# A change to a kernel

A Trainium2 kernel in raw Bass. Each change is traced through the code before it is run; then its result is given, and at the end why.

## The reference

~~~python
import numpy as np
import jax
import jax.numpy as jnp
def _softmax(x, axis=-1):
    return jax.nn.softmax(x, axis=axis)
def _gelu(x):
    return jax.nn.gelu(x, approximate=True)
def _silu(x):
    return jax.nn.silu(x)
def _sigmoid(x):
    return jax.nn.sigmoid(x)
def _layernorm(x, axis=-1, eps=1e-05):
    m = jnp.mean(x, axis=axis, keepdims=True)
    v = jnp.var(x, axis=axis, keepdims=True)
    return (x - m) / jnp.sqrt(v + eps)
def _scatter_add(tgt, idx, src, axis=0):
    return tgt.at[idx].add(src)
def _segment_sum(src, seg, n):
    return jax.ops.segment_sum(src, seg, n)
kernel_name = 'mk_rec_standalone_d1_rec_r8_242de6'
def setup_inputs(seed: int=0):
    np.random.seed(seed)
    _w = jnp.asarray
    def _rec_inputs():
        import jax
        import jax.numpy as jnp
        _rk = jax.random.key(seed)
        r_x = -0.000718957 + 1.00057 * jax.random.normal(jax.random.fold_in(_rk, 1), (512, 40, 32), jnp.float32)
        return r_x
    r_x = _rec_inputs()
    def _L0_rec_setup():
        import jax, jax.numpy as jnp
        import numpy as np
        B, F0, D = (256, 40, 32)
        LAYER0, LAYER1 = (128, 128)
        key = jax.random.key(seed)
        k1, k2, k3 = jax.random.split(key, 3)
        x = jax.random.normal(k1, (B, F0, D), dtype=jnp.float32)
        W0 = jax.random.normal(k2, (F0, F0, LAYER0), dtype=jnp.float32) * 0.05
        b0 = jnp.zeros((LAYER0,), dtype=jnp.float32)
        W1 = jax.random.normal(k3, (F0, LAYER0 // 2, LAYER1), dtype=jnp.float32) * 0.05
        b1 = jnp.zeros((LAYER1,), dtype=jnp.float32)
        return {'x': x, 'W0': W0, 'b0': b0, 'W1': W1, 'b1': b1}
    _L0_rec_all = _L0_rec_setup()
    _L0_rec_in = {k: v for k, v in _L0_rec_all.items() if k in ('W0', 'b0', 'W1', 'b1')}
    del _L0_rec_all
    return {'r_x': r_x, 'L0_rec_W0': _L0_rec_in['W0'], 'L0_rec_b0': _L0_rec_in['b0'], 'L0_rec_W1': _L0_rec_in['W1'], 'L0_rec_b1': _L0_rec_in['b1']}
def reference(r_x, L0_rec_W0, L0_rec_b0, L0_rec_W1, L0_rec_b1):
    import jax
    import jax.numpy as jnp
    def _L0_rec_ref(x, W0, b0, W1, b1):
        import jax, jax.numpy as jnp
        import numpy as np
        B, F0, D = (256, 40, 32)
        LAYER0, LAYER1 = (128, 128)
        h0 = jax.nn.relu(jnp.einsum('bid,bjd,ijs->bsd', x, x, W0) + b0[None, :, None])
        half = LAYER0 // 2
        next_hidden, direct0 = (h0[:, :half, :], h0[:, half:, :])
        direct1 = jax.nn.relu(jnp.einsum('bid,bjd,ijs->bsd', x, next_hidden, W1) + b1[None, :, None])
        result = jnp.concatenate([direct0, direct1], axis=1)
        return jnp.sum(result, axis=-1)
    y = _L0_rec_ref(r_x, L0_rec_W0, L0_rec_b0, L0_rec_W1, L0_rec_b1)
    return y
_drawn_inputs = setup_inputs
def setup_inputs(seed=0):
    import zlib
    import numpy as np
    out = dict(_drawn_inputs(seed))
    spreads = {'L0_rec_b0': (0.0, 0.312), 'L0_rec_b1': (0.0, 0.1)}
    factors = {}
    for name, (base, spread) in spreads.items():
        noise = np.random.default_rng([zlib.crc32(name.encode()), seed]).standard_normal(out[name].shape)
        drawn = base * np.exp(spread * noise) if base else spread * noise
        out[name] = jnp.asarray(drawn.astype(out[name].dtype))
    for name, factor in factors.items():
        out[name] = (out[name] * factor).astype(out[name].dtype)
    return out
~~~

## The kernel

This version passes the check below.

~~~python
from contextlib import ExitStack
import numpy as np
import concourse.bass as bass
from concourse import mybir
B, F, D = 512, 40, 32
S0, S1 = 128, 128
HALF = S0 // 2
N = B * D
NC = 512
CHUNKS = N // NC
BC = NC // D
XR = 2 * F
ROT = 128 // F
K0 = ROT * F
T0 = (F // 2 + 1) // ROT
K1 = 128
T1 = F * HALF // K1
T = T0 + T1
POOL, DVE, NATIVE = "pool", "dve", "native"
LAG = 6
RING = 3
BC_SLOTS, PROD_SLOTS, HI_SLOTS, LO_SLOTS = 3, 6, 14, 7
def _0(i, mode=DVE):
    return (0, tuple(t for t in (2 * i, 2 * i + 1) if t < T0), mode, 2 if i < 2 else 1)
def _1(i, mode=POOL):
    return (1, (2 * i, 2 * i + 1), mode, 0)
FULL = [_0(2), _1(0), _1(1), _0(3), _1(2), _1(3), _1(4), _1(5), _0(0), _1(6), _1(7), _0(1), _1(8), _1(9)]
PLACES = len(FULL)
def only(ahead, modes={}):
    return [p[:2] + (modes.get(p[3], p[2]), p[3]) if p[3] in ahead else None for p in FULL]
PHASES = {
    "pre": only((2,), {2: NATIVE}),
    "first": only((1, 2), {1: NATIVE}),
    "full": FULL,
    "late": only((0, 1)),
    "last": only((0,)),
}
PHASE_OF = {-2: "pre", -1: "first", CHUNKS - 2: "late", CHUNKS - 1: "last"}
WAYS = (POOL, DVE, NATIVE)
def phase_of(c):
    return PHASE_OF.get(c, "full") if isinstance(c, int) else "full"
def counted(phase, k, ways):
    return sum(p is not None and p[2] in ways for p in PHASES[phase][:k])
def done(c, k=PLACES, ways=WAYS):
    if isinstance(c, int):
        return sum(counted(phase_of(b), PLACES, ways) for b in range(-2, c)) + counted(phase_of(c), k, ways)
    before = counted("pre", PLACES, ways) + counted("first", PLACES, ways) + counted("full", k, ways)
    return counted("full", PLACES, ways) * c + before
def slot(u, k, slots):
    return ((1 + u) % RING * PLACES + k) % slots
def last_user(c, k, slots, ways):
    while True:
        k -= slots
        if k < 0:
            c, k = c - 1, k + PLACES
        if isinstance(c, int) and c < -2:
            return None
        pair = PHASES[phase_of(c)][k]
        if pair is not None and pair[2] in ways:
            return c, k, pair[2]
def rows_of(layer):
    return K1 if layer else K0
def sel_tables():
    sel = np.zeros((XR, T, 128), np.float32)
    for half in range(2):
        for t in range(T0):
            for p in range(K0):
                sel[2 * ((p // ROT + ROT * t + p % ROT) % F) + half, t, p] = 1
        for t in range(T1):
            for p in range(K1):
                sel[2 * (2 * t + p // HALF) + half, T0 + t, p] = 1
    p = np.arange(128)
    flags = np.stack([p % 2 == 1, p % ROT > 0, p % ROT < ROT - 1], 1).astype(np.float32)
    return sel, flags
def build(nc, xT, w0_ij, w0_ji, w1, b0, b1, sel_dram, flags_dram, yT):
    f32, f32r = mybir.dt.float32, mybir.dt.float32r
    ALU, ACT = mybir.AluOpType, mybir.ActivationFunctionType
    AX = mybir.AxisListType.X
    with ExitStack() as ctx:
        def sb(name, shape, dt=f32):
            return ctx.enter_context(nc.sbuf_tensor(name, shape, dt))
        def ps(name, shape):
            return ctx.enter_context(nc.psum_tensor(name, shape, f32))
        def sem(name):
            return ctx.enter_context(nc.semaphore(name))
        w = sb("w", [128, T, S0])
        w_hi = sb("w_hi", [128, T, S0], f32r)
        w_lo = sb("w_lo", [128, T, S0], f32r)
        sel = sb("sel", [XR, T, 128], f32r)
        flags = sb("flags", [128, 3])
        bias0 = sb("bias0", [128, 1])
        bias0h = sb("bias0h", [128, 1])
        bias1 = sb("bias1", [128, 1])
        x_rows = sb("x_rows", [XR, RING, NC])
        x_cut = sb("x_cut", [XR, NC], f32r)
        x_half = sb("x_half", [XR, RING, NC], f32r)
        x_left = sb("x_left", [128, RING, NC])
        h = sb("h", [128, RING, NC])
        direct0 = sb("direct0", [128, RING, NC])
        direct1 = sb("direct1", [128, RING, NC])
        prod = sb("prod", [128, PROD_SLOTS, 2, NC])
        prod_hi = sb("prod_hi", [128, HI_SLOTS, 2, NC], f32r)
        prod_lo = sb("prod_lo", [128, LO_SLOTS, 2, NC], f32r)
        y0 = sb("y0", [128, B])
        y1 = sb("y1", [128, B])
        flat = prod[:].rearrange("p s e n -> p (s e n)")
        sel_in = flat[:XR, :T * 128].rearrange("p (t s) -> p t s", s=128)
        w0_back = flat[:, T * 128:(T + T0) * 128].rearrange("p (t s) -> p t s", s=S0)
        bc = ps("bc", [128, BC_SLOTS, 2, NC])
        acc0 = ps("acc0", [128, NC])
        acc1 = ps("acc1", [128, NC])
        sel_loaded, w0_loaded, w1_loaded, bias_loaded = sem("sel_loaded"), sem("w0_loaded"), sem("w1_loaded"), sem("bias_loaded")
        x_rows_loaded = [sem(f"x_rows_loaded{i}") for i in range(RING)]
        x_left_loaded = [sem(f"x_left_loaded{i}") for i in range(RING)]
        sel_ready = sem("sel_ready")
        w0_summed, w0_hi_ready, w0_ready = sem("w0_summed"), sem("w0_hi_ready"), sem("w0_ready")
        w1_hi_ready, w1_ready = sem("w1_hi_ready"), sem("w1_ready")
        x_cut_ready = sem("x_cut_ready")
        x_half_ready = sem("x_half_ready")
        bc_ready = sem("bc_ready")
        prod_ready = sem("prod_ready")
        hi_ready = sem("hi_ready")
        pool_lo_ready = sem("pool_lo_ready")
        dve_lo_ready = sem("dve_lo_ready")
        pair_done = sem("pair_done")
        h_ready = sem("h_ready")
        direct0_ready = sem("direct0_ready")
        direct1_ready = sem("direct1_ready")
        y_ready = sem("y_ready")
        y_stored = sem("y_stored")
        block = ctx.enter_context(nc.Block())
        def turns(engine, turn):
            turn(-2, -3, 0)
            turn(-1, -2, 0)
            turn(0, -1, 0)
            loops = (CHUNKS - 3) // RING
            with engine.Fori(0, loops) as it:
                for u in range(RING):
                    turn(it * RING + (1 + u), u, it)
            for c in range(1 + RING * loops, CHUNKS):
                turn(c, (c - 1) % RING, (c - 1) // RING)
        def ring(u, ahead=0):
            return (1 + u + ahead) % RING
        def filling(u, it, ahead):
            return it + ((1 + u + ahead) // RING + 1)
        def has_layer0(c):
            return not isinstance(c, int) or -1 <= c < CHUNKS - 1
        def has_before(c):
            return not isinstance(c, int) or c >= 1
        def makes_x(c):
            return not isinstance(c, int) or -1 <= c < CHUNKS - 3
        def wait_halves_free(engine, c, k, slots):
            user = last_user(c, k, slots, (POOL, DVE))
            if user is not None:
                engine.wait_ge(pair_done, done(user[0], user[1] + 1))
        @block.sync
        def _(sp):
            def load_chunk(c, i):
                x_of = xT[:, bass.ds(c * NC, NC)].unsqueeze(1)
                sp.dma_start(x_rows[:, i, :], x_of.broadcast_to([F, 2, NC])).then_inc(x_rows_loaded[i], 16)
                sp.dma_start(x_left[:K0, i, :], x_of.broadcast_to([F, ROT, NC])).then_inc(x_left_loaded[i], 16)
            sp.dma_start(sel_in, sel_dram).then_inc(sel_loaded, 16)
            for c in range(RING):
                load_chunk(c, c)
            def refill(c, i):
                sp.wait_ge(x_half_ready, c - (RING - 1))
                sp.wait_ge(prod_ready, done(c - (RING + 1)))
                load_chunk(c, i)
            loops = (CHUNKS - RING - 1) // RING
            refill(RING, 0)
            with sp.Fori(0, loops) as it:
                for u in range(RING):
                    refill(it * RING + (RING + 1 + u), (1 + u) % RING)
            for c in range(RING + 1 + RING * loops, CHUNKS):
                refill(c, c % RING)
            sp.wait_ge(y_ready, 1)
            sp.dma_start(yT[:HALF, :], y0[HALF:, :]).then_inc(y_stored, 16)
            sp.dma_start(yT[HALF:, :], y1[:]).then_inc(y_stored, 16)
            sp.wait_ge(y_stored, 32)
        @block.gpsimd
        def _(pool):
            def halve(c, i):
                pool.wait_ge(x_cut_ready, c + 1)
                nc.gpsimd.tensor_tensor(x_half[:, i, :], x_rows[:, i, :], x_cut[:].bitcast(f32),
                                        ALU.subtract).then_inc(x_half_ready, 1)
            halve(0, 0)
            halve(1, 1)
            def turn(c, u, it):
                for k, pair in enumerate(PHASES[phase_of(c)]):
                    if pair is not None and pair[2] == POOL:
                        p, hi, lo = slot(u, k, PROD_SLOTS), slot(u, k, HI_SLOTS), slot(u, k, LO_SLOTS)
                        pool.wait_ge(hi_ready, done(c, k + 1, (POOL, DVE)))
                        wait_halves_free(pool, c, k, LO_SLOTS)
                        nc.gpsimd.tensor_tensor(prod_lo[:, lo], prod[:, p], prod_hi[:, hi].bitcast(f32),
                                                ALU.subtract).then_inc(pool_lo_ready, 1)
                    if k == X_AT and makes_x(c):
                        if has_before(c) or c == 0:
                            pool.wait_ge(bc_ready, done(c))
                        halve(c + 3, ring(u, 3))
            turns(pool, turn)
        @block.scalar
        def _(act):
            act.dma_start(w[:K0, :T0, :], w0_ij).then_inc(w0_loaded, 16)
            act.dma_start(w0_back[:K0], w0_ji).then_inc(w0_loaded, 16)
            act.dma_start(flags[:], flags_dram).then_inc(bias_loaded, 16)
            act.dma_start(bias0[:], b0).then_inc(bias_loaded, 16)
            act.dma_start(bias0h[:HALF], b0[:HALF]).then_inc(bias_loaded, 16)
            act.dma_start(bias0h[HALF:], b0[:HALF]).then_inc(bias_loaded, 16)
            act.dma_start(bias1[:], b1).then_inc(bias_loaded, 16)
            act.dma_start(w[:, T0:, :], w1).then_inc(w1_loaded, 16)
            def cut(c, i, times):
                act.wait_ge(x_rows_loaded[i], times * 16)
                if not isinstance(c, int) or c > 0:
                    act.wait_ge(x_half_ready, c)
                nc.scalar.activation(x_cut[:], x_rows[:, i, :], ACT.Copy, scale=flags[:XR, 0:1]).then_inc(x_cut_ready, 1)
            act.wait_ge(bias_loaded, 80)
            cut(0, 0, 1)
            act.wait_ge(sel_loaded, 16)
            nc.scalar.copy(sel[:], sel_in).then_inc(sel_ready, 1)
            act.wait_ge(w0_summed, 1)
            nc.scalar.copy(w_hi[:K0, :T0, :], w[:K0, :T0, :]).then_inc(w0_hi_ready, 1)
            cut(1, 1, 1)
            def read_acc0(c, i, pairs):
                act.wait_ge(pair_done, pairs)
                nc.scalar.activation(h[:HALF, i, :], acc0[:HALF, :], ACT.Relu, bias=bias0h[:HALF])
                nc.scalar.activation(h[HALF:, i, :], acc0[:HALF, :], ACT.Relu, bias=bias0h[HALF:]).then_inc(h_ready, 1)
                nc.scalar.activation(direct0[HALF:, i, :], acc0[HALF:, :], ACT.Relu, bias=bias0[HALF:]).then_inc(direct0_ready, 1)
            def read_acc1(c, i):
                act.wait_ge(pair_done, done(c))
                nc.scalar.activation(direct1[:, i, :], acc1[:], ACT.Relu, bias=bias1[:]).then_inc(direct1_ready, 1)
            def turn(c, u, it):
                for k, pair in enumerate(PHASES[phase_of(c)]):
                    if pair is not None and pair[2] != NATIVE:
                        layer, tiles, mode, ahead = pair
                        rows, nt, hi = rows_of(layer), len(tiles), slot(u, k, HI_SLOTS)
                        act.wait_ge(prod_ready, done(c, k + 1))
                        wait_halves_free(act, c, k, HI_SLOTS)
                        of = bc[:rows, slot(u, k, BC_SLOTS), :nt, :] if mode == DVE else prod[:rows, slot(u, k, PROD_SLOTS), :nt, :]
                        nc.scalar.copy(prod_hi[:rows, hi, :nt, :], of).then_inc(hi_ready, 1)
                    if k == ACC1_AT and has_before(c):
                        read_acc1(c - 1, ring(u, -1))
                    if k == ACC0_AT and has_layer0(c):
                        read_acc0(c + 1, ring(u, 1), done(c, LAYER0_END))
                    if k == X_AT and makes_x(c):
                        cut(c + 3, ring(u, 3), filling(u, it, 3))
                if isinstance(c, int) and c == -1:
                    act.wait_ge(w1_loaded, 16)
                    nc.scalar.copy(w_hi[:, T0:, :], w[:, T0:, :]).then_inc(w1_hi_ready, 1)
                if isinstance(c, int) and c == CHUNKS - 1:
                    read_acc1(c, ring(u))
            turns(act, turn)
        @block.vector
        def _(dve):
            dve.wait_ge(w0_loaded, 32)
            dve.wait_ge(bias_loaded, 80)
            for t, flag in ((0, 1), (T0 - 1, 2)):
                nc.vector.scalar_tensor_tensor(w[:K0, t, :], w0_back[:K0, t, :], flags[:K0, flag:flag + 1],
                                               w[:K0, t, :], ALU.mult, ALU.add)
            nc.vector.tensor_tensor(w[:K0, 1:T0 - 1, :], w[:K0, 1:T0 - 1, :], w0_back[:K0, 1:T0 - 1, :],
                                    ALU.add).then_inc(w0_summed, 1)
            dve.wait_ge(w0_hi_ready, 1)
            nc.vector.tensor_tensor(w_lo[:K0, :T0, :], w[:K0, :T0, :], w_hi[:K0, :T0, :].bitcast(f32),
                                    ALU.subtract).then_inc(w0_ready, 1)
            def reduce0(c, i):
                dve.wait_ge(direct0_ready, c + 1)
                nc.vector.tensor_reduce(y0[HALF:, bass.ds(c * BC, BC)],
                                        direct0[HALF:, i, :].rearrange("p (b d) -> p b d", d=D), AX, ALU.add)
            def reduce1(c, i):
                dve.wait_ge(direct1_ready, c + 1)
                return nc.vector.tensor_reduce(y1[:, bass.ds(c * BC, BC)],
                                               direct1[:, i, :].rearrange("p (b d) -> p b d", d=D), AX, ALU.add)
            def low(c, u, k, tiles):
                nt, hi, lo = len(tiles), slot(u, k, HI_SLOTS), slot(u, k, LO_SLOTS)
                dve.wait_ge(hi_ready, done(c, k + 1, (POOL, DVE)))
                wait_halves_free(dve, c, k, LO_SLOTS)
                nc.vector.tensor_tensor(prod_lo[:K0, lo, :nt, :], bc[:K0, slot(u, k, BC_SLOTS), :nt, :],
                                        prod_hi[:K0, hi, :nt, :].bitcast(f32), ALU.subtract).then_inc(dve_lo_ready, 1)
            def turn(c, u, it):
                places = PHASES[phase_of(c)]
                owed = None
                for k, pair in enumerate(places):
                    if pair is not None:
                        layer, tiles, mode, ahead = pair
                        rows, nt, i = rows_of(layer), len(tiles), ring(u, ahead)
                        b, p = slot(u, k, BC_SLOTS), slot(u, k, PROD_SLOTS)
                        dve.wait_ge(bc_ready, done(c, k + 1))
                        if layer == 0 and tiles[0] == 0:
                            dve.wait_ge(x_left_loaded[i], filling(u, it, ahead) * 16)
                        if layer == 1 and tiles[0] == 0:
                            dve.wait_ge(h_ready, c + 1)
                        if mode != DVE:
                            user = last_user(c, k, PROD_SLOTS, (POOL, NATIVE))
                            if user is not None and user[2] == POOL:
                                dve.wait_ge(pool_lo_ready, done(user[0], user[1] + 1, (POOL,)))
                            elif user is not None:
                                dve.wait_ge(pair_done, done(user[0], user[1] + 1))
                        fixed = (h if layer else x_left)[:rows, i, :].unsqueeze(1).broadcast_to([rows, nt, NC])
                        to = bc[:rows, b, :nt, :] if mode == DVE else prod[:rows, p, :nt, :]
                        nc.vector.tensor_tensor(to, bc[:rows, b, :nt, :], fixed, ALU.mult).then_inc(prod_ready, 1)
                        if mode == DVE:
                            owed = k
                    if owed is not None and (owed < k or k + 1 == PLACES or places[k + 1] is None):
                        low(c, u, owed, places[owed][1])
                        owed = None
                    if k == REDUCE0_AT and has_layer0(c):
                        reduce0(c + 1, ring(u, 1))
                    if k == REDUCE1_AT and has_before(c):
                        reduce1(c - 1, ring(u, -1))
                if isinstance(c, int) and c == -1:
                    dve.wait_ge(w1_hi_ready, 1)
                    nc.vector.tensor_tensor(w_lo[:, T0:, :], w[:, T0:, :], w_hi[:, T0:, :].bitcast(f32),
                                            ALU.subtract).then_inc(w1_ready, 1)
                if isinstance(c, int) and c == CHUNKS - 1:
                    reduce1(c, ring(u)).then_inc(y_ready, 1)
            turns(dve, turn)
        @block.tensor
        def _(pe):
            def broadcast(c, u, k):
                pair = PHASES[phase_of(c)][k]
                if pair is None:
                    return
                layer, tiles, mode, ahead = pair
                i, b = ring(u, ahead), slot(u, k, BC_SLOTS)
                if layer == 0 and tiles[0] == 0:
                    pe.wait_ge(x_half_ready, c + ahead + 1)
                user = last_user(c, k, BC_SLOTS, WAYS)
                if user is not None and user[2] == DVE:
                    pe.wait_ge(dve_lo_ready, done(user[0], user[1] + 1, (DVE,)))
                elif user is not None:
                    pe.wait_ge(prod_ready, done(user[0], user[1] + 1))
                for e, t in enumerate(tiles):
                    last = nc.tensor.matmul(bc[:rows_of(layer), b, e, :], sel[:, layer * T0 + t, :rows_of(layer)],
                                            x_half[:, i, :], start=True, stop=True)
                last.then_inc(bc_ready, 1)
            def contract(c, u, k):
                pair = PHASES[phase_of(c)][k]
                if pair is None:
                    return
                layer, tiles, mode, ahead = pair
                rows, acc = rows_of(layer), acc1 if layer else acc0
                p, hi, lo = slot(u, k, PROD_SLOTS), slot(u, k, HI_SLOTS), slot(u, k, LO_SLOTS)
                first, final = tiles[0] == 0, tiles[-1] == (T1 if layer else T0) - 1
                if first and layer == 0:
                    if isinstance(c, int) and c == -2:
                        pe.wait_ge(w0_ready, 1)
                    else:
                        pe.wait_ge(direct0_ready, c + ahead)
                if first and layer == 1:
                    if isinstance(c, int) and c == 0:
                        pe.wait_ge(w1_ready, 1)
                    else:
                        pe.wait_ge(direct1_ready, c)
                if mode == NATIVE:
                    pe.wait_ge(prod_ready, done(c, k + 1))
                    for e, t in enumerate(tiles):
                        last = nc.tensor.matmul(acc[:], w[:rows, layer * T0 + t, :], prod[:rows, p, e, :],
                                                start=(first and e == 0), stop=(final and e == len(tiles) - 1))
                else:
                    pe.wait_ge(hi_ready, done(c, k + 1, (POOL, DVE)))
                    for e, t in enumerate(tiles):
                        nc.tensor.matmul(acc[:], w_hi[:rows, layer * T0 + t, :], prod_hi[:rows, hi, e, :],
                                         start=(first and e == 0), stop=False)
                        nc.tensor.matmul(acc[:], w_lo[:rows, layer * T0 + t, :], prod_hi[:rows, hi, e, :],
                                         start=False, stop=False)
                    lo_ready = pool_lo_ready if mode == POOL else dve_lo_ready
                    pe.wait_ge(lo_ready, done(c, k + 1, (mode,)))
                    for e, t in enumerate(tiles):
                        last = nc.tensor.matmul(acc[:], w_hi[:rows, layer * T0 + t, :], prod_lo[:rows, lo, e, :],
                                                start=False, stop=(final and e == len(tiles) - 1))
                last.then_inc(pair_done, 1)
            pe.wait_ge(sel_ready, 1)
            def turn(c, u, it):
                if isinstance(c, int) and c == -2:
                    for k in range(LAG):
                        broadcast(c, u, k)
                for k in range(PLACES):
                    if k + LAG < PLACES:
                        broadcast(c, u, k + LAG)
                    elif not isinstance(c, int) or c < CHUNKS - 1:
                        broadcast(c + 1, u + 1, k + LAG - PLACES)
                    contract(c, u, k)
            turns(pe, turn)
LAYER0_END = 1 + next(k for k, p in enumerate(FULL) if p[0] == 0 and p[1][-1] == T0 - 1)
ACC1_AT = 4
ACC0_AT = 8
REDUCE1_AT = 6
REDUCE0_AT = 10
X_AT = 11
def kernel(r_x, L0_rec_W0, L0_rec_b0, L0_rec_W1, L0_rec_b1):
    import concourse.bacc as bacc
    from concourse.bass_utils import run_bass_kernel_spmd
    f32 = mybir.dt.float32
    x, w0, w1 = np.asarray(r_x), np.asarray(L0_rec_W0), np.asarray(L0_rec_W1)
    p, q = np.ogrid[:K0, :T0]
    i = p // ROT + 0 * q
    j = (i + ROT * q + p % ROT) % F
    sel, flags = sel_tables()
    arrays = {
        "x_dram": np.ascontiguousarray(x.transpose(1, 0, 2).reshape(F, N)),
        "w0_ij_dram": np.ascontiguousarray(w0[i, j]),
        "w0_ji_dram": np.ascontiguousarray(w0[j, i]),
        "w1_dram": np.ascontiguousarray(w1.reshape(T1, K1, S1).transpose(1, 0, 2)),
        "b0_dram": np.asarray(L0_rec_b0).reshape(S0, 1),
        "b1_dram": np.asarray(L0_rec_b1).reshape(S1, 1),
        "sel_dram": sel,
        "flags_dram": flags,
    }
    nc = bacc.Bacc("TRN2", target_bir_lowering=False, num_devices=1)
    d = {k: nc.dram_tensor(k, v.shape, f32, kind="ExternalInput").ap() for k, v in arrays.items()}
    y = nc.dram_tensor("y_dram", (S0 - HALF + S1, B), f32, kind="ExternalOutput").ap()
    build(nc, d["x_dram"], d["w0_ij_dram"], d["w0_ji_dram"], d["w1_dram"], d["b0_dram"],
          d["b1_dram"], d["sel_dram"], d["flags_dram"], y)
    r = run_bass_kernel_spmd(nc, [arrays], core_ids=[0])
    return np.ascontiguousarray(r.results[0]["y_dram"].T)
~~~

## The check

Each version is built for the chip and then run in the instruction-level simulator with its race detector on. The run must end, and the outputs must be finite and agree with the reference within bounds. A version can fail by a data race, a semaphore race, a deadlock, NaN or inf, wrong values, a read of memory that it has not written, or a refusal by the build. The simulator fills memory that was never written with NaN and refuses most reads of bytes that still belong to an earlier tile. The race detector takes semaphore waits and drains, with what follows from them, as order. Queue order serves between TensorE's matmuls and transposes, except in the row-tile case below; on another engine it does not order a compute instruction's write after an earlier compute instruction's read, whatever the distance. It also counts as data races, when nothing orders them, two engines on one PSUM bank and 32-partition quadrant, reads included; two matmuls from different row tiles of one tiling mode into one bank and quadrant; and two Pool instructions in which different Q7 cores both read or both write the same 16 partitions, the cores being counted from each operand's start partition. A wait on an engine's compute instruction covers its earlier compute instructions. Most reads of SBUF or PSUM bytes last written under another tensor's name are refused, padding included.

## Change 1, to the kernel above

~~~diff
--- before.py
+++ after.py
@@ -17,25 +17,23 @@
 T1 = F * HALF // K1
 T = T0 + T1
 POOL, DVE, NATIVE = "pool", "dve", "native"
-LAG = 6
+LAG = 5
 RING = 3
 BC_SLOTS, PROD_SLOTS, HI_SLOTS, LO_SLOTS = 3, 6, 14, 7
 def _0(i, mode=DVE):
     return (0, tuple(t for t in (2 * i, 2 * i + 1) if t < T0), mode, 2 if i < 2 else 1)
 def _1(i, mode=POOL):
     return (1, (2 * i, 2 * i + 1), mode, 0)
-FULL = [_0(2), _1(0), _1(1), _0(3), _1(2), _1(3), _1(4), _1(5), _0(0), _1(6), _1(7), _0(1), _1(8), _1(9)]
+FULL = [_0(2), _1(0), _1(1), _0(3), _1(2), _1(3), _1(4), _1(5), _0(0), _1(6), _1(7), _0(1), _1(8), _1(9, NATIVE)]
 PLACES = len(FULL)
-def only(ahead, modes={}):
-    return [p[:2] + (modes.get(p[3], p[2]), p[3]) if p[3] in ahead else None for p in FULL]
+START = [_0(i, NATIVE)[:3] + (1,) for i in range(4)] + [_0(0), _0(1)]
 PHASES = {
-    "pre": only((2,), {2: NATIVE}),
-    "first": only((1, 2), {1: NATIVE}),
+    "first": [None] * (PLACES - len(START)) + START,
     "full": FULL,
-    "late": only((0, 1)),
-    "last": only((0,)),
+    "late": [p if p[3] < 2 else None for p in FULL],
+    "last": [p if p[3] < 1 else None for p in FULL],
 }
-PHASE_OF = {-2: "pre", -1: "first", CHUNKS - 2: "late", CHUNKS - 1: "last"}
+PHASE_OF = {-1: "first", CHUNKS - 2: "late", CHUNKS - 1: "last"}
 WAYS = (POOL, DVE, NATIVE)
 def phase_of(c):
     return PHASE_OF.get(c, "full") if isinstance(c, int) else "full"
@@ -43,8 +41,8 @@
     return sum(p is not None and p[2] in ways for p in PHASES[phase][:k])
 def done(c, k=PLACES, ways=WAYS):
     if isinstance(c, int):
-        return sum(counted(phase_of(b), PLACES, ways) for b in range(-2, c)) + counted(phase_of(c), k, ways)
-    before = counted("pre", PLACES, ways) + counted("first", PLACES, ways) + counted("full", k, ways)
+        return sum(counted(phase_of(b), PLACES, ways) for b in range(-1, c)) + counted(phase_of(c), k, ways)
+    before = counted("first", PLACES, ways) + counted("full", k, ways)
     return counted("full", PLACES, ways) * c + before
 def slot(u, k, slots):
     return ((1 + u) % RING * PLACES + k) % slots
@@ -53,7 +51,7 @@
         k -= slots
         if k < 0:
             c, k = c - 1, k + PLACES
-        if isinstance(c, int) and c < -2:
+        if isinstance(c, int) and c < -1:
             return None
         pair = PHASES[phase_of(c)][k]
         if pair is not None and pair[2] in ways:
@@ -72,7 +70,7 @@
     p = np.arange(128)
     flags = np.stack([p % 2 == 1, p % ROT > 0, p % ROT < ROT - 1], 1).astype(np.float32)
     return sel, flags
-def build(nc, xT, w0_ij, w0_ji, w1, b0, b1, sel_dram, flags_dram, yT):
+def build(nc, xT, w0_ij, w0_ji, w1, sel_dram, columns_dram, yT):
     f32, f32r = mybir.dt.float32, mybir.dt.float32r
     ALU, ACT = mybir.AluOpType, mybir.ActivationFunctionType
     AX = mybir.AxisListType.X
@@ -87,34 +85,36 @@
         w_hi = sb("w_hi", [128, T, S0], f32r)
         w_lo = sb("w_lo", [128, T, S0], f32r)
         sel = sb("sel", [XR, T, 128], f32r)
-        flags = sb("flags", [128, 3])
-        bias0 = sb("bias0", [128, 1])
-        bias0h = sb("bias0h", [128, 1])
-        bias1 = sb("bias1", [128, 1])
+        columns = sb("columns", [128, 6])
+        is_low, rotated, short = (columns[:, i:i + 1] for i in range(3))
+        bias0, bias0h, bias1 = (columns[:, i:i + 1] for i in range(3, 6))
         x_rows = sb("x_rows", [XR, RING, NC])
         x_cut = sb("x_cut", [XR, NC], f32r)
         x_half = sb("x_half", [XR, RING, NC], f32r)
         x_left = sb("x_left", [128, RING, NC])
-        h = sb("h", [128, RING, NC])
-        direct0 = sb("direct0", [128, RING, NC])
-        direct1 = sb("direct1", [128, RING, NC])
+        outputs = sb("outputs", [128, 3, RING, NC])
+        h = outputs[:, 0]
+        direct0 = outputs[:, 1]
+        direct1 = outputs[:, 2]
         prod = sb("prod", [128, PROD_SLOTS, 2, NC])
         prod_hi = sb("prod_hi", [128, HI_SLOTS, 2, NC], f32r)
         prod_lo = sb("prod_lo", [128, LO_SLOTS, 2, NC], f32r)
         y0 = sb("y0", [128, B])
         y1 = sb("y1", [128, B])
-        flat = prod[:].rearrange("p s e n -> p (s e n)")
+        flat = outputs[:].rearrange("p o i n -> p (o i n)")
         sel_in = flat[:XR, :T * 128].rearrange("p (t s) -> p t s", s=128)
         w0_back = flat[:, T * 128:(T + T0) * 128].rearrange("p (t s) -> p t s", s=S0)
         bc = ps("bc", [128, BC_SLOTS, 2, NC])
         acc0 = ps("acc0", [128, NC])
         acc1 = ps("acc1", [128, NC])
-        sel_loaded, w0_loaded, w1_loaded, bias_loaded = sem("sel_loaded"), sem("w0_loaded"), sem("w1_loaded"), sem("bias_loaded")
+        columns_loaded, sel0_loaded, sel1_loaded = sem("columns_loaded"), sem("sel0_loaded"), sem("sel1_loaded")
+        w0_loaded, w1_loaded = sem("w0_loaded"), sem("w1_loaded")
         x_rows_loaded = [sem(f"x_rows_loaded{i}") for i in range(RING)]
         x_left_loaded = [sem(f"x_left_loaded{i}") for i in range(RING)]
         sel_ready = sem("sel_ready")
-        w0_summed, w0_hi_ready, w0_ready = sem("w0_summed"), sem("w0_hi_ready"), sem("w0_ready")
-        w1_hi_ready, w1_ready = sem("w1_hi_ready"), sem("w1_ready")
+        w0_summed = sem("w0_summed")
+        w_hi_ready = sem("w_hi_ready")
+        w_lo_ready = sem("w_lo_ready")
         x_cut_ready = sem("x_cut_ready")
         x_half_ready = sem("x_half_ready")
         bc_ready = sem("bc_ready")
@@ -130,7 +130,6 @@
         y_stored = sem("y_stored")
         block = ctx.enter_context(nc.Block())
         def turns(engine, turn):
-            turn(-2, -3, 0)
             turn(-1, -2, 0)
             turn(0, -1, 0)
             loops = (CHUNKS - 3) // RING
@@ -145,6 +144,11 @@
             return it + ((1 + u + ahead) // RING + 1)
         def has_layer0(c):
             return not isinstance(c, int) or -1 <= c < CHUNKS - 1
+        def layer0_end(c):
+            return 1 + max(k for k, p in enumerate(PHASES[phase_of(c)])
+                           if p is not None and p[0] == 0 and p[3] == 1)
+        def at(c, place):
+            return PLACES - 1 if isinstance(c, int) and c == -1 else place
         def has_before(c):
             return not isinstance(c, int) or c >= 1
         def makes_x(c):
@@ -159,9 +163,12 @@
                 x_of = xT[:, bass.ds(c * NC, NC)].unsqueeze(1)
                 sp.dma_start(x_rows[:, i, :], x_of.broadcast_to([F, 2, NC])).then_inc(x_rows_loaded[i], 16)
                 sp.dma_start(x_left[:K0, i, :], x_of.broadcast_to([F, ROT, NC])).then_inc(x_left_loaded[i], 16)
-            sp.dma_start(sel_in, sel_dram).then_inc(sel_loaded, 16)
-            for c in range(RING):
-                load_chunk(c, c)
+            sp.dma_start(columns[:], columns_dram).then_inc(columns_loaded, 16)
+            load_chunk(0, 0)
+            sp.dma_start(sel_in[:, :T0, :], sel_dram[:, :T0, :]).then_inc(sel0_loaded, 16)
+            load_chunk(1, 1)
+            sp.dma_start(sel_in[:, T0:, :], sel_dram[:, T0:, :]).then_inc(sel1_loaded, 16)
+            load_chunk(2, 2)
             def refill(c, i):
                 sp.wait_ge(x_half_ready, c - (RING - 1))
                 sp.wait_ge(prod_ready, done(c - (RING + 1)))
@@ -184,7 +191,13 @@
                 nc.gpsimd.tensor_tensor(x_half[:, i, :], x_rows[:, i, :], x_cut[:].bitcast(f32),
                                         ALU.subtract).then_inc(x_half_ready, 1)
             halve(0, 0)
+            pool.wait_ge(w_hi_ready, 1)
+            nc.gpsimd.tensor_tensor(w_lo[:K0, :T0, :], w[:K0, :T0, :], w_hi[:K0, :T0, :].bitcast(f32),
+                                    ALU.subtract).then_inc(w_lo_ready, 1)
             halve(1, 1)
+            pool.wait_ge(w_hi_ready, 2)
+            nc.gpsimd.tensor_tensor(w_lo[:, T0:, :], w[:, T0:, :], w_hi[:, T0:, :].bitcast(f32),
+                                    ALU.subtract).then_inc(w_lo_ready, 1)
             def turn(c, u, it):
                 for k, pair in enumerate(PHASES[phase_of(c)]):
                     if pair is not None and pair[2] == POOL:
@@ -202,24 +215,23 @@
         def _(act):
             act.dma_start(w[:K0, :T0, :], w0_ij).then_inc(w0_loaded, 16)
             act.dma_start(w0_back[:K0], w0_ji).then_inc(w0_loaded, 16)
-            act.dma_start(flags[:], flags_dram).then_inc(bias_loaded, 16)
-            act.dma_start(bias0[:], b0).then_inc(bias_loaded, 16)
-            act.dma_start(bias0h[:HALF], b0[:HALF]).then_inc(bias_loaded, 16)
-            act.dma_start(bias0h[HALF:], b0[:HALF]).then_inc(bias_loaded, 16)
-            act.dma_start(bias1[:], b1).then_inc(bias_loaded, 16)
             act.dma_start(w[:, T0:, :], w1).then_inc(w1_loaded, 16)
             def cut(c, i, times):
                 act.wait_ge(x_rows_loaded[i], times * 16)
                 if not isinstance(c, int) or c > 0:
                     act.wait_ge(x_half_ready, c)
-                nc.scalar.activation(x_cut[:], x_rows[:, i, :], ACT.Copy, scale=flags[:XR, 0:1]).then_inc(x_cut_ready, 1)
-            act.wait_ge(bias_loaded, 80)
+                nc.scalar.activation(x_cut[:], x_rows[:, i, :], ACT.Copy, scale=is_low[:XR]).then_inc(x_cut_ready, 1)
+            act.wait_ge(columns_loaded, 16)
             cut(0, 0, 1)
-            act.wait_ge(sel_loaded, 16)
-            nc.scalar.copy(sel[:], sel_in).then_inc(sel_ready, 1)
+            act.wait_ge(sel0_loaded, 16)
+            nc.scalar.copy(sel[:, :T0, :], sel_in[:, :T0, :]).then_inc(sel_ready, 1)
             act.wait_ge(w0_summed, 1)
-            nc.scalar.copy(w_hi[:K0, :T0, :], w[:K0, :T0, :]).then_inc(w0_hi_ready, 1)
+            nc.scalar.copy(w_hi[:K0, :T0, :], w[:K0, :T0, :]).then_inc(w_hi_ready, 1)
             cut(1, 1, 1)
+            act.wait_ge(sel1_loaded, 16)
+            nc.scalar.copy(sel[:, T0:, :], sel_in[:, T0:, :]).then_inc(sel_ready, 1)
+            act.wait_ge(w1_loaded, 16)
+            nc.scalar.copy(w_hi[:, T0:, :], w[:, T0:, :]).then_inc(w_hi_ready, 1)
             def read_acc0(c, i, pairs):
                 act.wait_ge(pair_done, pairs)
                 nc.scalar.activation(h[:HALF, i, :], acc0[:HALF, :], ACT.Relu, bias=bias0h[:HALF])
@@ -227,7 +239,7 @@
                 nc.scalar.activation(direct0[HALF:, i, :], acc0[HALF:, :], ACT.Relu, bias=bias0[HALF:]).then_inc(direct0_ready, 1)
             def read_acc1(c, i):
                 act.wait_ge(pair_done, done(c))
-                nc.scalar.activation(direct1[:, i, :], acc1[:], ACT.Relu, bias=bias1[:]).then_inc(direct1_ready, 1)
+                nc.scalar.activation(direct1[:, i, :], acc1[:], ACT.Relu, bias=bias1).then_inc(direct1_ready, 1)
             def turn(c, u, it):
                 for k, pair in enumerate(PHASES[phase_of(c)]):
                     if pair is not None and pair[2] != NATIVE:
@@ -239,28 +251,23 @@
                         nc.scalar.copy(prod_hi[:rows, hi, :nt, :], of).then_inc(hi_ready, 1)
                     if k == ACC1_AT and has_before(c):
                         read_acc1(c - 1, ring(u, -1))
-                    if k == ACC0_AT and has_layer0(c):
-                        read_acc0(c + 1, ring(u, 1), done(c, LAYER0_END))
+                    if k == at(c, ACC0_AT) and has_layer0(c):
+                        read_acc0(c + 1, ring(u, 1), done(c, layer0_end(c)))
                     if k == X_AT and makes_x(c):
                         cut(c + 3, ring(u, 3), filling(u, it, 3))
-                if isinstance(c, int) and c == -1:
-                    act.wait_ge(w1_loaded, 16)
-                    nc.scalar.copy(w_hi[:, T0:, :], w[:, T0:, :]).then_inc(w1_hi_ready, 1)
                 if isinstance(c, int) and c == CHUNKS - 1:
                     read_acc1(c, ring(u))
             turns(act, turn)
         @block.vector
         def _(dve):
             dve.wait_ge(w0_loaded, 32)
-            dve.wait_ge(bias_loaded, 80)
-            for t, flag in ((0, 1), (T0 - 1, 2)):
-                nc.vector.scalar_tensor_tensor(w[:K0, t, :], w0_back[:K0, t, :], flags[:K0, flag:flag + 1],
+            dve.wait_ge(columns_loaded, 16)
+            for t, flag in ((0, rotated), (T0 - 1, short)):
+                nc.vector.scalar_tensor_tensor(w[:K0, t, :], w0_back[:K0, t, :], flag[:K0],
                                                w[:K0, t, :], ALU.mult, ALU.add)
             nc.vector.tensor_tensor(w[:K0, 1:T0 - 1, :], w[:K0, 1:T0 - 1, :], w0_back[:K0, 1:T0 - 1, :],
                                     ALU.add).then_inc(w0_summed, 1)
-            dve.wait_ge(w0_hi_ready, 1)
-            nc.vector.tensor_tensor(w_lo[:K0, :T0, :], w[:K0, :T0, :], w_hi[:K0, :T0, :].bitcast(f32),
-                                    ALU.subtract).then_inc(w0_ready, 1)
+            dve.wait_ge(w0_summed, 1)
             def reduce0(c, i):
                 dve.wait_ge(direct0_ready, c + 1)
                 nc.vector.tensor_reduce(y0[HALF:, bass.ds(c * BC, BC)],
@@ -297,19 +304,16 @@
                         fixed = (h if layer else x_left)[:rows, i, :].unsqueeze(1).broadcast_to([rows, nt, NC])
                         to = bc[:rows, b, :nt, :] if mode == DVE else prod[:rows, p, :nt, :]
                         nc.vector.tensor_tensor(to, bc[:rows, b, :nt, :], fixed, ALU.mult).then_inc(prod_ready, 1)
-                        if mode == DVE:
-                            owed = k
-                    if owed is not None and (owed < k or k + 1 == PLACES or places[k + 1] is None):
+                    if owed is not None:
+                        low(c, u, owed, places[owed][1])
+                    owed = k if pair is not None and pair[2] == DVE else None
+                    if owed is not None and (k + 1 == PLACES or places[k + 1] is None):
                         low(c, u, owed, places[owed][1])
                         owed = None
-                    if k == REDUCE0_AT and has_layer0(c):
+                    if k == at(c, REDUCE0_AT) and has_layer0(c):
                         reduce0(c + 1, ring(u, 1))
                     if k == REDUCE1_AT and has_before(c):
                         reduce1(c - 1, ring(u, -1))
-                if isinstance(c, int) and c == -1:
-                    dve.wait_ge(w1_hi_ready, 1)
-                    nc.vector.tensor_tensor(w_lo[:, T0:, :], w[:, T0:, :], w_hi[:, T0:, :].bitcast(f32),
-                                            ALU.subtract).then_inc(w1_ready, 1)
                 if isinstance(c, int) and c == CHUNKS - 1:
                     reduce1(c, ring(u)).then_inc(y_ready, 1)
             turns(dve, turn)
@@ -323,6 +327,8 @@
                 i, b = ring(u, ahead), slot(u, k, BC_SLOTS)
                 if layer == 0 and tiles[0] == 0:
                     pe.wait_ge(x_half_ready, c + ahead + 1)
+                if isinstance(c, int) and c == 0 and layer == 1 and tiles[0] == 0:
+                    pe.wait_ge(sel_ready, 2)
                 user = last_user(c, k, BC_SLOTS, WAYS)
                 if user is not None and user[2] == DVE:
                     pe.wait_ge(dve_lo_ready, done(user[0], user[1] + 1, (DVE,)))
@@ -341,13 +347,15 @@
                 p, hi, lo = slot(u, k, PROD_SLOTS), slot(u, k, HI_SLOTS), slot(u, k, LO_SLOTS)
                 first, final = tiles[0] == 0, tiles[-1] == (T1 if layer else T0) - 1
                 if first and layer == 0:
-                    if isinstance(c, int) and c == -2:
-                        pe.wait_ge(w0_ready, 1)
+                    if isinstance(c, int) and c + ahead == 0:
+                        pe.wait_ge(w0_summed, 1)
                     else:
                         pe.wait_ge(direct0_ready, c + ahead)
+                    if isinstance(c, int) and c + ahead == 1:
+                        pe.wait_ge(w_lo_ready, 1)
                 if first and layer == 1:
                     if isinstance(c, int) and c == 0:
-                        pe.wait_ge(w1_ready, 1)
+                        pe.wait_ge(w_lo_ready, 2)
                     else:
                         pe.wait_ge(direct1_ready, c)
                 if mode == NATIVE:
@@ -370,17 +378,16 @@
                 last.then_inc(pair_done, 1)
             pe.wait_ge(sel_ready, 1)
             def turn(c, u, it):
-                if isinstance(c, int) and c == -2:
-                    for k in range(LAG):
-                        broadcast(c, u, k)
-                for k in range(PLACES):
+                start = PLACES - len(START) if isinstance(c, int) and c == -1 else 0
+                for k in range(start, start + LAG if start else 0):
+                    broadcast(c, u, k)
+                for k in range(start, PLACES):
                     if k + LAG < PLACES:
                         broadcast(c, u, k + LAG)
                     elif not isinstance(c, int) or c < CHUNKS - 1:
                         broadcast(c + 1, u + 1, k + LAG - PLACES)
                     contract(c, u, k)
             turns(pe, turn)
-LAYER0_END = 1 + next(k for k, p in enumerate(FULL) if p[0] == 0 and p[1][-1] == T0 - 1)
 ACC1_AT = 4
 ACC0_AT = 8
 REDUCE1_AT = 6
@@ -395,20 +402,19 @@
     i = p // ROT + 0 * q
     j = (i + ROT * q + p % ROT) % F
     sel, flags = sel_tables()
+    b0, b1 = np.asarray(L0_rec_b0), np.asarray(L0_rec_b1)
     arrays = {
         "x_dram": np.ascontiguousarray(x.transpose(1, 0, 2).reshape(F, N)),
         "w0_ij_dram": np.ascontiguousarray(w0[i, j]),
         "w0_ji_dram": np.ascontiguousarray(w0[j, i]),
         "w1_dram": np.ascontiguousarray(w1.reshape(T1, K1, S1).transpose(1, 0, 2)),
-        "b0_dram": np.asarray(L0_rec_b0).reshape(S0, 1),
-        "b1_dram": np.asarray(L0_rec_b1).reshape(S1, 1),
         "sel_dram": sel,
-        "flags_dram": flags,
+        "columns_dram": np.concatenate([flags, np.stack([b0, np.tile(b0[:HALF], 2), b1], 1)], 1),
     }
     nc = bacc.Bacc("TRN2", target_bir_lowering=False, num_devices=1)
     d = {k: nc.dram_tensor(k, v.shape, f32, kind="ExternalInput").ap() for k, v in arrays.items()}
     y = nc.dram_tensor("y_dram", (S0 - HALF + S1, B), f32, kind="ExternalOutput").ap()
-    build(nc, d["x_dram"], d["w0_ij_dram"], d["w0_ji_dram"], d["w1_dram"], d["b0_dram"],
-          d["b1_dram"], d["sel_dram"], d["flags_dram"], y)
+    build(nc, d["x_dram"], d["w0_ij_dram"], d["w0_ji_dram"], d["w1_dram"], d["sel_dram"],
+          d["columns_dram"], y)
     r = run_bass_kernel_spmd(nc, [arrays], core_ids=[0])
     return np.ascontiguousarray(r.results[0]["y_dram"].T)
~~~

### Trace

1. Hunks in order.
- Constants: `LAG` 6→5; place 13 of `FULL` becomes NATIVE; "pre" is gone; "first" is 8 Nones followed by `START`.
- `done`, `last_user`: the lower bound moves from -2 to -1.
- Storage: `columns` [128,6] replaces four small tensors. `h`, `direct0`, `direct1` become views of `outputs`. `sel_in` and `w0_back` move from `prod` to `outputs`.
- Semaphores: `columns_loaded`, `sel0_loaded`, `sel1_loaded`, `w_hi_ready`, `w_lo_ready`; `sel_ready` counts to 2.
- Helpers: turn -2 removed; `layer0_end` and `at` added.
- SP: new load order, `sel` in two parts. Pool: both `w_lo` subtractions. ACT: both `sel` and `w_hi` copies before the turns.
- DVE: a wait on its own `w0_summed`, and new `owed` logic. PE: waits `sel_ready` 2, `w0_summed` 1, `w_lo_ready` 1 and 2, and starts at place 8.
- Host: `columns_dram` is packed.

2. Numbers: ROT=3, K0=120, T0=7, T1=20, T=27, CHUNKS=32. "first" holds places 8-11 native (tiles 0-6, chunk 0) and 12-13 DVE (tiles 0-3, chunk 1). Turn 0 places 0 and 3 give chunk 1 its tiles 4-6. `done(-1)`=6. In the symbolic case, `counted("full")*c` plus 6 plus the partial count agrees with the integer sum.

3. Space: w, w_hi, w_lo, sel take 4·13824=55296; columns 24; x_rows, x_half, x_left 3·6144=18432; x_cut 2048; outputs 18432; prod 24576; prod_hi 57344; prod_lo 28672; y 4096. The sum is 208920 of about 212,800 bytes. The old small tensors also came to 24 bytes. PSUM stays at 6+1+1 banks.

4. Do the staging views fit? `outputs` has 4608 floats per partition. `sel_in` takes 0-3455 and `w0_back` 3456-4351. They are disjoint, inside, and under the single name `outputs`.

5. Can ACT overwrite `sel_in` while its own copy still reads? Queue order does not serve here. In turn -1 `read_acc0` writes h slot 0 (floats 0-511) and direct0 slot 0 (1536-2047, partitions 64-127). The second `sel` copy reads 896-3455 on partitions 0-79, an overlap on partitions 64-79. ACT first waits `pair_done` ≥ `done(-1,12)`=4, the increment of contract(-1,11). PE order in turn -1: k=8 broadcasts 13; k=9 broadcasts (0,0); k=10 broadcasts (0,1), where `pe.wait_ge(sel_ready, 2)` stands; k=11 broadcasts (0,2), then contracts 11. So the fourth `pair_done` follows both `sel` copies, which closes it.

6. `w0_back` lies in direct1 slots 0-2, first written by `read_acc1(0)` in turn 1. ACT has waited `w0_summed` ≥ 1, attached to DVE's last reader, which covers both earlier ones. Closed. The DMAs into both views are waited for before any copy or sum.

7. Does turn -1 deadlock, with `read_acc0` at place 13?
- PE broadcasts 8-12. Slot reuse makes 11 wait for `prod_ready` 1 and 12 for `prod_ready` 2 and `x_half_ready` 2. Pool's halve(1) needs `w_hi_ready` 1, cut(1) and DVE's sum, none of which needs PE.
- Broadcast 13 waits for `prod_ready` 3.
- Broadcast (0,1) waits for `dve_lo_ready` 1. low(12) runs after multiply 13, whose broadcast is already issued, and needs ACT's hi(12).
- Broadcast (0,2) waits for `dve_lo_ready` 2. hi(13) stands before `read_acc0` in ACT's order, so it runs.
- Contract 11 gives `pair_done` 4, `read_acc0(0)` runs, and `direct0_ready` 1 lets DVE's reduce0(0) pass.
- At k=12 broadcast (0,3) wants `dve_lo_ready` 3, low(0,0), after multiply (0,1). That needs `h_ready` 1, bc (0,1), and `pair_done` 2 for its `prod` slot; all exist. Contract(-1,12) then passes `direct0_ready` 1. No cycle.

8. `owed`: at k=13 in "first", low(12) runs, then `owed`=13 and low(13) at once by `k + 1 == PLACES`. In `FULL`, low(0) follows multiply 1, low(3) follows 4. In "late" and "last" no DVE place precedes a None. Every DVE place gets one low.

9. Middle turn with LAG 5. Broadcast k+5 precedes contract k and wants place k+2 freed. low(k+2) follows multiply k+3, whose broadcast is out; its hi slot dates from k-12, its lo slot from k-5 or earlier. ACT's place 4 waits for `done(c-1)`, and contract(c-1,13) needs only the product of place 13 after broadcast (c,4), which needs `prod_ready` of (c,1). Place 8 waits for contract 3, preceded by broadcast 8, which wants product 5. DVE gives it after `pair_done` of contract(c-1,13), which stands earlier in PE's order. Pool at 11 waits for broadcast 13, issued at k=8 after product 10. Closed.

10. Native place 13: PE reads `w[:, T0+18..19]` as fp32. Its DMA is waited for by ACT before the second `w_hi` copy, followed by Pool's `w_lo_ready` 2, which PE awaits at contract(0,1). `start` is False, and `stop` falls on tile 19. The `prod` slot goes next to (c+1,5), where DVE finds a NATIVE user and waits `pair_done`. ACT, Pool and the hi/lo counts skip the place by mode. `last_user(c,6,7)` steps over (c-1,13) to (c-1,6), so the lo slot is guarded; no symbolic walk goes back further than c-1, for c=1 the full turn 0.

11. `w_hi`/`w_lo` of layer 0: first use is contract(-1,12), with `pe.wait_ge(w_lo_ready, 1)`. Chunk 0 uses only `w` after `w0_summed`. Pool reads and writes SBUF from partition 0, so each Q7 core stays on its own partitions.

12. Refill of chunk 3 waits `prod_ready` ≥ 6, all products on x_left slot 0, and `x_half_ready` ≥ 1. x_left waits in turn -1 are 16 on slots 0 and 1, since `filling` gives 1. Halve(3) waits `bc_ready` `done(0)`, covering chunk 0's broadcasts.

13. acc0: contract(-1,12) waits `direct0_ready` 1, attached to ACT's last reader of chunk 0, so no bank conflict arises.

14. Last turns: turn 30 reads acc0 for chunk 31 at place 8; turn 31 contracts ten layer 1 pairs, then `read_acc1(31)` and `y_ready`. The packed columns are is_low, rotated, short, b0, doubled low b0, b1, matching the slices; all are [P,1] fp32 and awaited by ACT and DVE.

15. No fault was found. The riskiest access is the direct0 slot 0 write over `sel_in`, closed by `pe.wait_ge(sel_ready, 2)` ahead of contract(-1,11). The forecast is a pass; what remains is a missed cycle in the shortened prologue.

Verdict before the run: it passes the check (chance of passing: 88 in 100).

### Result

The version passed the check.

## Why change 1 passed

A near version deadlocked:

~~~text
DeadlockException: Deadlock detected!
simulate(): machine quiescent with 14 timeline(s) still parked — deadlock:
  Core 0: DVE waits for PE, PE waits for DVE.
  The program has branches, so an instruction said to be still to come may never run.
  Core 0: DVE is stuck at I-1053 (TensorTensor, kernel.py:305): pair_done (Sem122) is 0 and must be >= 1. PE I-1746 (Matmult, kernel.py:362) would add 1, but comes 3 instructions after I-1742, where PE is stuck; 111 more instructions would add to it.
  Core 0: PE is stuck at I-1742 (Matmult, kernel.py:336
~~~

From that version to this one (the hunks that bear on the fault; 7 others are left out):

~~~diff
--- before.py
+++ after.py
@@ -19,5 +19,4 @@
 POOL, DVE, NATIVE = "pool", "dve", "native"
 LAG = 5
-START_LAG = 3
 RING = 3
 BC_SLOTS, PROD_SLOTS, HI_SLOTS, LO_SLOTS = 3, 6, 14, 7
@@ -28,14 +27,12 @@
 FULL = [_0(2), _1(0), _1(1), _0(3), _1(2), _1(3), _1(4), _1(5), _0(0), _1(6), _1(7), _0(1), _1(8), _1(9, NATIVE)]
 PLACES = len(FULL)
-def only(ahead, modes={}):
-    return [p[:2] + (modes.get(p[3], p[2]), p[3]) if p[3] in ahead else None for p in FULL]
+START = [_0(i, NATIVE)[:3] + (1,) for i in range(4)] + [_0(0), _0(1)]
 PHASES = {
-    "pre": only((2,), {2: NATIVE}),
-    "first": only((1, 2), {1: NATIVE}),
+    "first": [None] * (PLACES - len(START)) + START,
     "full": FULL,
-    "late": only((0, 1)),
-    "last": only((0,)),
+    "late": [p if p[3] < 2 else None for p in FULL],
+    "last": [p if p[3] < 1 else None for p in FULL],
 }
-PHASE_OF = {-2: "pre", -1: "first", CHUNKS - 2: "late", CHUNKS - 1: "last"}
+PHASE_OF = {-1: "first", CHUNKS - 2: "late", CHUNKS - 1: "last"}
 WAYS = (POOL, DVE, NATIVE)
 def phase_of(c):
@@ -377,10 +379,8 @@
             pe.wait_ge(sel_ready, 1)
             def turn(c, u, it):
-                if isinstance(c, int) and c == -2:
-                    start()
-                    return
-                if isinstance(c, int) and c == -1:
-                    return
-                for k in range(PLACES):
+                start = PLACES - len(START) if isinstance(c, int) and c == -1 else 0
+                for k in range(start, start + LAG if start else 0):
+                    broadcast(c, u, k)
+                for k in range(start, PLACES):
                     if k + LAG < PLACES:
                         broadcast(c, u, k + LAG)
@@ -388,15 +388,5 @@
                         broadcast(c + 1, u + 1, k + LAG - PLACES)
                     contract(c, u, k)
-            def start():
-                here = [(c, c - 1, k) for c in (-2, -1) for k in range(PLACES) if PHASES[phase_of(c)][k]]
-                ahead = here + [(0, -1, k) for k in range(LAG)]
-                for n in range(len(here)):
-                    for at in ahead[:START_LAG + 1] if n == 0 else ahead[START_LAG + n:START_LAG + n + 1]:
-                        broadcast(*at)
-                    contract(*here[n])
-                for at in ahead[START_LAG + len(here):]:
-                    broadcast(*at)
             turns(pe, turn)
-LAYER0_END = 1 + next(k for k, p in enumerate(FULL) if p[0] == 0 and p[1][-1] == T0 - 1)
 ACC1_AT = 4
 ACC0_AT = 8
~~~

The easiest place to break is PE's prologue. In turn -1 it issues broadcasts 8 to 13 before the first contract: 8 to 12 in the first loop, and 13 at k=8, just ahead of contract 8. `BC_SLOTS` is 3, so broadcast 11 waits for `prod_ready` 1, broadcast 12 for `prod_ready` 2 and broadcast 13 for `prod_ready` 3. DVE's first three native products must therefore not need `pair_done` yet.

The line that ensures this is `"first": [None] * (PLACES - len(START)) + START`. The native pairs sit at consecutive places 8 to 11. With u=-2 their `prod` slots are 0, 1, 2, 3, and `last_user` finds no earlier user.

The near version spread them over (-2,8), (-2,11), (-1,0), (-1,3). All four fall on `bc` slot 1. Their `prod` slots are 4, 1, 4, 1, so the product of (-1,0) waits for `pair_done` 1, from contract(-2,8). But `ahead[:START_LAG + 1] if n == 0` issues all four broadcasts before that contract, and broadcast (-1,3) waits for `prod_ready` 3, which is exactly that product.

The message gives DVE stuck at I-1053 on `pair_done` 0 needing 1, with PE's increment I-1746 three instructions after I-1742. Its PE line is cut off, so broadcast (-1,3) as I-1742 is likely, by the slot arithmetic. The rule comes from code and message: an engine whose wait depends on its own later increment never reaches that increment.

On a chip. No chip run of this version is shown, and a pass in the simulator leaves that open.

The trace in hindsight. The forecast was right. Step 7 decided it, by following PE, DVE, ACT and Pool through the shortened prologue. Its waits recount correctly: `prod_ready` 1, 2 and 3, `dve_lo_ready` 1, 2 and 3, and `pair_done` 2 for the `prod` slot of (0,1). It did not state why the products of places 8 to 11 wait for no `pair_done`, which is the point the near version fails. The pass settles, for the simulator, the doubt left in step 15 about a missed cycle, and the overlays of steps 5 and 6.

To carry over. When a prologue issues several producers ahead of the first consumer, compute the slot of each early item in every ring, here `bc` and `prod`, and check that no early item waits for an increment that stands later in the same engine's program.
